# Start-up and steady-state rescheduling of the group-norm and depthwise-conv kernel: load and statistics order, norm arithmetic, and the Pool halo copy

A Trainium2 kernel in raw Bass, reviewed for correctness before it was run.

## The reference

~~~python
import numpy as np
import jax
import jax.numpy as jnp
def _softmax(x, axis=-1):
    return jax.nn.softmax(x, axis=axis)
def _gelu(x):
    return jax.nn.gelu(x, approximate=True)
def _silu(x):
    return jax.nn.silu(x)
def _sigmoid(x):
    return jax.nn.sigmoid(x)
def _layernorm(x, axis=-1, eps=1e-5):
    m = jnp.mean(x, axis=axis, keepdims=True)
    v = jnp.var(x, axis=axis, keepdims=True)
    return (x - m) / jnp.sqrt(v + eps)
def _scatter_add(tgt, idx, src, axis=0):
    return tgt.at[idx].add(src)
def _segment_sum(src, seg, n):
    return jax.ops.segment_sum(src, seg, n)
kernel_name = 'mk_conv_preact_d1_conv_nchw384_6276e6'
def setup_inputs(seed: int = 0):
    np.random.seed(seed)
    _w = jnp.asarray
    def _rec_inputs():
        import jax
        import jax.numpy as jnp
        _gk = jax.random.key(seed)
        x = -0.0001476 + 0.9999 * jax.random.normal(jax.random.fold_in(_gk, 1), (32, 384, 56, 56), jnp.float32)
        return x
    x = _rec_inputs()
    def _L0_conv_setup():
        import jax, jax.numpy as jnp
        import numpy as np
        C = 384
        def dwconv(x, w, pad_h, pad_w, stride=(1, 1)):
            return jax.lax.conv_general_dilated(x, w, window_strides=stride, padding=((pad_h, pad_h), (pad_w, pad_w)), dimension_numbers=('NCHW', 'OIHW', 'NCHW'), feature_group_count=C)
        key = jax.random.key(seed)
        ks = jax.random.split(key, 12)
        f = lambda k, shape: jax.random.normal(k, shape, dtype=jnp.float32) * 0.05
        return {'x': jax.random.normal(ks[0], (32, C, 56, 56), dtype=jnp.float32), 'w77': f(ks[1], (C, 1, 7, 7)), 'b77': f(ks[2], (C,)), 'w53': f(ks[3], (C, 1, 5, 3)), 'b53': f(ks[4], (C,)), 'w35': f(ks[5], (C, 1, 3, 5)), 'b35': f(ks[6], (C,)), 'w7w': f(ks[7], (C, 1, 1, 7)), 'w7h': f(ks[8], (C, 1, 7, 1)), 'w5w': f(ks[9], (C, 1, 1, 5)), 'w5h': f(ks[10], (C, 1, 5, 1))}
    _L0_conv_all = _L0_conv_setup()
    _L0_conv_in = {k: v for k, v in _L0_conv_all.items() if k in ('w77', 'b77', 'w53', 'b53', 'w35', 'b35', 'w7w', 'w7h', 'w5w', 'w5h', )}
    del _L0_conv_all
    return {
        "x": x,
        "L0_conv_w77": _L0_conv_in["w77"],
        "L0_conv_b77": _L0_conv_in["b77"],
        "L0_conv_w53": _L0_conv_in["w53"],
        "L0_conv_b53": _L0_conv_in["b53"],
        "L0_conv_w35": _L0_conv_in["w35"],
        "L0_conv_b35": _L0_conv_in["b35"],
        "L0_conv_w7w": _L0_conv_in["w7w"],
        "L0_conv_w7h": _L0_conv_in["w7h"],
        "L0_conv_w5w": _L0_conv_in["w5w"],
        "L0_conv_w5h": _L0_conv_in["w5h"],
    }
def reference(x, L0_conv_w77, L0_conv_b77, L0_conv_w53, L0_conv_b53, L0_conv_w35, L0_conv_b35, L0_conv_w7w, L0_conv_w7h, L0_conv_w5w, L0_conv_w5h):
    import jax
    import jax.numpy as jnp
    def _L0_conv_ref(x, w77, b77, w53, b53, w35, b35, w7w, w7h, w5w, w5h):
        import jax, jax.numpy as jnp
        import numpy as np
        C = 384
        def dwconv(x, w, pad_h, pad_w, stride=(1, 1)):
            return jax.lax.conv_general_dilated(x, w, window_strides=stride, padding=((pad_h, pad_h), (pad_w, pad_w)), dimension_numbers=('NCHW', 'OIHW', 'NCHW'), feature_group_count=C)
        bias = (b77 + b53 + b35)[None, :, None, None]
        out = dwconv(x, w77, 3, 3) + dwconv(x, w53, 2, 1) + dwconv(x, w35, 1, 2) + dwconv(dwconv(x, w7w, 0, 3), w7h, 3, 0) + dwconv(dwconv(x, w5w, 0, 2), w5h, 2, 0) + bias
        return out
    def _gn(v, G=32, eps=1e-5):
        B_, C_, H_, W_ = v.shape
        g = v.reshape(B_, G, C_ // G, H_, W_)
        m = jnp.mean(g, axis=(2, 3, 4), keepdims=True)
        s = jnp.var(g, axis=(2, 3, 4), keepdims=True)
        return ((g - m) / jnp.sqrt(s + eps)).reshape(v.shape)
    def _ln_c(v, eps=1e-6):
        m = jnp.mean(v, axis=1, keepdims=True)
        s = jnp.var(v, axis=1, keepdims=True)
        return (v - m) / jnp.sqrt(s + eps)
    def _ln_t(v, eps=1e-5):
        m = jnp.mean(v, axis=-1, keepdims=True)
        s = jnp.var(v, axis=-1, keepdims=True)
        return (v - m) / jnp.sqrt(s + eps)
    def _to_tokens(v):
        B_, C_, H_, W_ = v.shape
        return v.reshape(B_, C_, H_ * W_).transpose(0, 2, 1)
    def _from_tokens(t, like):
        B_, C_, H_, W_ = like.shape
        return t.transpose(0, 2, 1).reshape(B_, C_, H_, W_)
    x = x + _L0_conv_ref(_gn(x), L0_conv_w77, L0_conv_b77, L0_conv_w53, L0_conv_b53, L0_conv_w35, L0_conv_b35, L0_conv_w7w, L0_conv_w7h, L0_conv_w5w, L0_conv_w5h)
    return x
_drawn_inputs = setup_inputs
def setup_inputs(seed=0):
    import zlib
    import numpy as np
    out = dict(_drawn_inputs(seed))
    spreads = {}
    factors = {'L0_conv_w7w': 3.654, 'L0_conv_w7h': 3.761, 'L0_conv_w5w': 4.756, 'L0_conv_w5h': 4.898}
    for name, (base, spread) in spreads.items():
        noise = np.random.default_rng([zlib.crc32(name.encode()), seed]).standard_normal(out[name].shape)
        drawn = base * np.exp(spread * noise) if base else spread * noise
        out[name] = jnp.asarray(drawn.astype(out[name].dtype))
    for name, factor in factors.items():
        out[name] = (out[name] * factor).astype(out[name].dtype)
    return out
~~~

## The kernel before

This version passed the check below.

~~~python
import concourse.bass as bass
from concourse import mybir
from contextlib import ExitStack
def kernel_body(nc: bass.Bass, x, w77, b77, w53, b53, w35, b35, w7w, w7h, w5w, w5h, out):
    fp32 = mybir.dt.float32
    fp16 = mybir.dt.float16
    ALU = mybir.AluOpType
    ACT = mybir.ActivationFunctionType
    AX = mybir.AxisListType
    B, C, H, W = x.shape
    P = 128
    GROUPS = 32
    CG = C // GROUPS
    Q = P // B
    ROWS = H // Q
    PIX = ROWS * W
    TW = 8
    NT = W // TW
    HR = ROWS // 2
    GAP = P - HR * TW
    PAD = 3
    TAPS = 2 * PAD + 1
    OW = TW + 2 * PAD
    OR = ROWS + 2 * PAD
    BAND = OR * OW
    HALF = W // 2
    BANK = 512
    SEG = 4 * TW
    HALO_AT = {(False, 0): (0, 0), (False, 1): (0, SEG), (True, 0): (P - SEG, P - SEG), (True, 1): (P - SEG, P - 2 * SEG)}
    CB = C // P
    CHUNK = 4
    NCH = CG // CHUNK
    LOAD_AT = (5, 6, 7, 8)
    XRING = 4
    STAT = 448
    NSTAT = CG * PIX // STAT
    PER_STEP = 2
    EARLY = 7
    N_EARLY = (CG - EARLY) * PER_STEP
    LATE = (NSTAT - N_EARLY) // PER_STEP
    VAR_AT = LATE + 3
    MATS_AT = {8: (1, 0), 0: (0, 1), 4: (0, 2)}
    EPS = 1e-5
    XSCALE = 256.0
    KSCALE = 16384.0
    taps_strip = nc.dram_tensor("taps_strip", [C * 2 * BAND + BAND], fp16, kind="Internal").ap()
    chan_dram = nc.dram_tensor("chan_dram", [2, C], fp32, kind="Internal").ap()
    stats_dram = nc.dram_tensor("stats_dram", [P, 3], fp32, kind="Internal").ap()
    ctx = ExitStack()
    with ctx:
        def sb(name, shape, dt):
            return ctx.enter_context(nc.sbuf_tensor(name, shape, dt))
        def sem(name):
            return ctx.enter_context(nc.semaphore(name))
        xin = sb("xin", [P, XRING, CG, PIX], fp32)
        xnorm = sb("xnorm", [P, 3, NT * P], fp32)
        xT = sb("xT", [P, 2, 2, NT * P], fp16)
        halo = sb("halo", [P, 2, NT * P], fp16)
        band = sb("band", [P, CG, 2, BAND], fp16)
        edge = sb("edge", [P, CG, 2, 2, PAD * OW], fp16)
        y = sb("y", [P, 2, PIX], fp32)
        chan = sb("chan", [P, 2, C], fp32)
        norm = sb("norm", [P, 2, 2], fp32)
        bns = sb("bns", [P, NSTAT, 6], fp32)
        triple = sb("triple", [P, 3], fp32)
        quad = sb("quad", [P, Q, 3], fp32)
        mv = sb("mv", [P, 2], fp32)
        tmp = sb("tmp", [P, 4], fp32)
        root = sb("root", [P, 1], fp32)
        pace = sb("pace", [P, 1], fp32)
        ones = sb("ones", [P, NT], fp16)
        ident = sb("ident", [P, P], fp32)
        k77 = sb("k77", [P, CB, TAPS, TAPS], fp32)
        k53 = sb("k53", [P, CB, 5, 3], fp32)
        k35 = sb("k35", [P, CB, 3, 5], fp32)
        k7w = sb("k7w", [P, CB, 7], fp32)
        k7h = sb("k7h", [P, CB, 7], fp32)
        k5w = sb("k5w", [P, CB, 5], fp32)
        k5h = sb("k5h", [P, CB, 5], fp32)
        tail = sb("tail", [1, BAND], fp16)
        bia = sb("bia", [P, 3, CB], fp32)
        outer7 = sb("outer7", [P, CB, 7, 7], fp32)
        outer5 = sb("outer5", [P, CB, 5, 5], fp32)
        kabs = sb("kabs", [P, CB, TAPS * TAPS], fp32)
        kmax = sb("kmax", [P, CB], fp32)
        krec = sb("krec", [P, CB], fp32)
        chcol = sb("chcol", [P, 2, CB], fp32)
        strip = sb("strip", [P, CB, 2, BAND], fp16)
        tps = ctx.enter_context(nc.psum_tensor("tps", [P, 2, 2 * BANK], fp32))
        cps = ctx.enter_context(nc.psum_tensor("cps", [P, 2, 2, BANK], fp32))
        weights_loaded = sem("weights_loaded")
        strip_zeroed = sem("strip_zeroed")
        ident_zeroed = sem("ident_zeroed")
        ident_ready = sem("ident_ready")
        setup_step = sem("setup_step")
        strip_ready = sem("strip_ready")
        chcol_ready = sem("chcol_ready")
        strip_saved = sem("strip_saved")
        chan_saved = sem("chan_saved")
        chan_loaded = sem("chan_loaded")
        x_loaded = [sem(f"x_loaded{q}") for q in range(Q)]
        x_stored = [sem(f"x_stored{k}") for k in range(NCH)]
        band_loaded = [sem(f"band_loaded{k}") for k in range(NCH)]
        triple_ready = sem("triple_ready")
        triple_saved = sem("triple_saved")
        quad_loaded = sem("quad_loaded")
        stat_step = sem("stat_step")
        var_ready = sem("var_ready")
        root_ready = sem("root_ready")
        norm_ready = sem("norm_ready")
        xnorm_ready = sem("xnorm_ready")
        transposed = sem("transposed")
        lo_ready = sem("lo_ready")
        conv_done = sem("conv_done")
        y_ready = sem("y_ready")
        sum_done = sem("sum_done")
        hi_ready = sem("hi_ready")
        halo_zeroed = sem("halo_zeroed")
        edge_zeroed = sem("edge_zeroed")
        band_zeroed = sem("band_zeroed")
        xnorm_zeroed = sem("xnorm_zeroed")
        halo_above = sem("halo_above")
        halo_rest = sem("halo_rest")
        edge_ready = sem("edge_ready")
        N_STAT_STEPS = 8
        def x_block(dram, g, q, k, chunk):
            return bass.AP(dram.tensor, (g * CG + k) * H * W + q * PIX,
                           [[C * H * W, B], [H * W, chunk], [1, PIX]])
        def x_slot(g, q, k, chunk):
            return xin[q * B:(q + 1) * B, bass.ds(g % XRING, 1), k:k + chunk, :]
        def halo_copy(slot, part, below):
            src_p, dst_p = HALO_AT[below, part]
            dst = halo[dst_p:dst_p + SEG, slot, :].rearrange("p (t c) -> p t c", c=P)
            src = xT[src_p:src_p + SEG, slot, part, :].rearrange("p (t c) -> p t c", c=P)
            return (dst[:, :, 0:P - B], src[:, :, B:P]) if below else (dst[:, :, B:P], src[:, :, 0:P - B])
        block = ctx.enter_context(nc.Block())
        @block.sync
        def _(sp):
            small = [(k77[:, :, :, :], w77, 49), (k53[:, :, :, :], w53, 15), (k35[:, :, :, :], w35, 15),
                     (k7w[:, :, :], w7w, 7), (k7h[:, :, :], w7h, 7), (k5w[:, :, :], w5w, 5), (k5h[:, :, :], w5h, 5),
                     (bia[:, 0, :], b77, 1), (bia[:, 1, :], b53, 1), (bia[:, 2, :], b35, 1)]
            for dst, src, n in small:
                sp.dma_start(dst, bass.AP(src.tensor, 0, [[CB * n, P], [1, CB * n]])).then_inc(weights_loaded, 16)
            sp.wait_ge(strip_ready, 1)
            sp.wait_ge(strip_zeroed, 1)
            sp.dma_start(bass.AP(taps_strip.tensor, 0, [[CB * 2 * BAND, P], [1, CB * 2 * BAND]]),
                         strip[:, :, :, :]).then_inc(strip_saved, 16)
            sp.dma_start(bass.AP(taps_strip.tensor, C * 2 * BAND, [[BAND, 1], [1, BAND]]),
                         tail[:, :]).then_inc(strip_saved, 16)
            def load_band(g, k):
                n = CHUNK * 2 * BAND
                dst = band[:, k * CHUNK:(k + 1) * CHUNK, :, :].rearrange("p c a n -> p (c a n)")
                base = (g * CG + k * CHUNK) * 2 * BAND
                for p0, h0, rows in ((0, 0, HR), (GAP, HR, HR)):
                    sp.dma_start(dst[p0:p0 + rows * TW, :],
                                 bass.AP(taps_strip.tensor, base + h0 * OW,
                                         [[OW, rows], [1, TW], [1, n]])).then_inc(band_loaded[k], 16)
            def share_triples(g):
                sp.wait_ge(triple_ready, g + 1)
                sp.dma_start(bass.AP(stats_dram.tensor, 0, [[3, Q], [3 * Q, B], [1, 3]]),
                             triple[:, :]).then_inc(triple_saved, 16)
            def fetch_quads(g):
                sp.wait_ge(triple_saved, (g + 1) * 16)
                sp.dma_start(quad[:, :, :].rearrange("p q v -> p (q v)"),
                             bass.AP(stats_dram.tensor, 0, [[0, Q], [3 * Q, B], [1, 3 * Q]])).then_inc(quad_loaded, 16)
            def store(g, k):
                sp.wait_ge(sum_done, g * CG + (k + 1) * CHUNK + 2)
                for q in (0, 2, 1, 3):
                    sp.dma_start(x_block(out, g, q, k * CHUNK, CHUNK), x_slot(g, q, k * CHUNK, CHUNK)).then_inc(x_stored[k], 16)
            sp.wait_ge(strip_saved, 32)
            sp.wait_ge(band_zeroed, 1)
            for k in range(NCH):
                load_band(0, k)
            share_triples(0)
            fetch_quads(0)
            def steps(g, first):
                for k in range(NCH):
                    sp.wait_ge(conv_done, g * CG + (k + 1) * CHUNK + 2)
                    sp.wait_ge(band_loaded[k], (g + 1) * 32)
                    load_band(g + 1, k)
                    if not first:
                        sp.wait_ge(x_stored[k], g * (16 * Q))
                    store(g, k)
                    if k == 0:
                        share_triples(g + 1)
                        fetch_quads(g + 1)
            steps(0, True)
            with sp.Fori(1, GROUPS - 1) as g:
                steps(g, False)
            for k in range(NCH):
                sp.wait_ge(x_stored[k], (GROUPS - 1) * (16 * Q))
                store(GROUPS - 1, k)
            for k in range(NCH):
                sp.wait_ge(x_stored[k], GROUPS * (16 * Q))
        @block.gpsimd
        def _(pool):
            nc.gpsimd.memset(ident[:, :], 0.0).then_inc(ident_zeroed, 1)
            nc.gpsimd.memset(tail[:, :], 0.0)
            nc.gpsimd.memset(strip[:, :, :, :], 0.0).then_inc(strip_zeroed, 1)
            pool.wait_ge(ident_zeroed, 1)
            nc.gpsimd.affine_select(out=ident[:, :], in_=ident[:, :], compare_op=ALU.not_equal, fill=1.0,
                                    base=0, pattern=[[-1, P]], channel_multiplier=1).then_inc(ident_ready, 1)
            nc.gpsimd.memset(band[:, :, :, :], 0.0).then_inc(band_zeroed, 1)
            nc.gpsimd.memset(xnorm[:, :, :], 0.0).then_inc(xnorm_zeroed, 1)
            nc.gpsimd.memset(ones[:, :], 1.0)
            nc.gpsimd.memset(halo[:, :, :], 0.0).then_inc(halo_zeroed, 1)
            nc.gpsimd.memset(edge[:, :, :, :, :], 0.0).then_inc(edge_zeroed, 1)
            nc.gpsimd.memset(y[:, 1, 0:1], 0.0).then_inc(conv_done, 2)
            pool.wait_ge(halo_zeroed, 1)
            nc.gpsimd.memset(y[:, 0, 0:1], 0.0).then_inc(sum_done, 2)
            def from_above(n, slot):
                pool.wait_ge(hi_ready, n + 1)
                dst, src = halo_copy(slot, 0, False)
                one = ones[0:SEG, :].unsqueeze(2).to_broadcast([SEG, NT, P - B])
                nc.gpsimd.tensor_tensor(dst, src, one, ALU.mult).then_inc(halo_above, 1)
            def steps(g, last):
                for i in range(CG):
                    n = g * CG + i
                    if i + 1 < CG or not last:
                        from_above(n + 1, (i + 1) % 2)
                    pool.wait_ge(y_ready, n + 3)
                    xs = xin[:, bass.ds(g % XRING, 1), i, :].rearrange("p a n -> p (a n)")
                    nc.gpsimd.tensor_tensor(xs, xs, y[:, i % 2, :], ALU.add).then_inc(sum_done, 1)
            from_above(0, 0)
            with pool.Fori(0, GROUPS - 1) as g:
                steps(g, False)
            steps(GROUPS - 1, True)
        @block.scalar
        def _(act):
            def load(g, q, k, chunk):
                act.dma_start(x_slot(g, q, k, chunk), x_block(x, g, q, k, chunk)).then_inc(x_loaded[q], 16)
            def normalise(g, i, slot):
                xs = xin[:, bass.ds(g % XRING, 1), i, :].rearrange("p a (h t w) -> p (a t) h w", h=ROWS, w=TW)
                nrm = norm[:, bass.ds(g % 2, 1), :].rearrange("p a n -> p (a n)")
                tiles = xnorm[:, slot, ::-1]
                tiles = bass.AP(tiles.tensor, tiles.offset, [tiles.ap[0], [-P, NT], [-GAP, 2], [-1, HR * TW]])
                nc.scalar.activation(tiles, xs, ACT.Identity, bias=nrm[:, 1:2],
                                     scale=nrm[:, 0:1]).then_inc(xnorm_ready, 1)
            def high(slot):
                nc.scalar.activation(xT[:, slot, 0, :], tps[:, slot, 0:NT * P], ACT.Copy).then_inc(hi_ready, 1)
            for k in range(0, CG, CHUNK):
                for q in (0, 2, 1, 3):
                    if k:
                        act.wait_ge(x_loaded[q], 16 * (k // CHUNK))
                    load(0, q, k, CHUNK)
            for q in (0, 2, 1, 3):
                act.wait_ge(x_loaded[q], 16 * NCH)
                load(1, q, 0, CG)
            act.wait_ge(chcol_ready, 1)
            act.dma_start(bass.AP(chan_dram.tensor, 0, [[CB, P], [C, 2], [1, CB]]), chcol[:, :, :]).then_inc(chan_saved, 16)
            def standard_deviation(g):
                act.wait_ge(var_ready, g + 1)
                nc.scalar.activation(root[:, :], tmp[:, 0:1], ACT.Sqrt).then_inc(root_ready, 1)
            act.wait_ge(chan_saved, 16)
            act.dma_start(chan[:, :, :], bass.AP(chan_dram.tensor, 0, [[0, P], [1, 2 * C]])).then_inc(chan_loaded, 16)
            standard_deviation(0)
            act.wait_ge(norm_ready, 1)
            act.wait_ge(xnorm_zeroed, 1)
            act.wait_ge(transposed, 3)
            normalise(0, 0, 0)
            normalise(0, 1, 1)
            act.wait_ge(transposed, 4)
            act.wait_ge(conv_done, 2)
            high(0)
            act.wait_ge(chan_loaded, 16)
            def load_ahead(g, q):
                act.wait_ge(x_loaded[q], (g - 1 + NCH) * 16)
                load(g, q, 0, CG)
            def steps(g, last):
                for i in range(CG):
                    n = g * CG + i
                    if type(g) is int and g == 0:
                        if i < Q:
                            load_ahead(2, i)
                        elif i >= CG - Q:
                            load_ahead(3, i - (CG - Q))
                    elif i in LOAD_AT and not (type(g) is int and g + 3 >= GROUPS):
                        if i == LOAD_AT[0]:
                            for k in range(NCH):
                                act.wait_ge(x_stored[k], g * (16 * Q))
                        load_ahead(g + 3, LOAD_AT.index(i))
                    if i + 1 < CG or not last:
                        act.wait_ge(transposed, n + 5)
                        act.wait_ge(conv_done, n + 2)
                        high((i + 1) % 2)
                    if i + 2 < CG or not last:
                        act.wait_ge(transposed, n + 3)
                        if i + 2 < CG:
                            normalise(g, i + 2, (i + 2) % 3)
                        else:
                            act.wait_ge(norm_ready, g + 2)
                            normalise(g + 1, i + 2 - CG, (i + 2) % 3)
                    act.wait_ge(conv_done, n + 3)
                    act.wait_ge(sum_done, n + 1)
                    nc.scalar.activation(y[:, i % 2, :].rearrange("p (h a w) -> p a h w", h=ROWS, w=HALF),
                                         cps[:, i % 2, :, 0:ROWS * HALF].rearrange("p a (h w) -> p a h w", w=HALF),
                                         ACT.Identity, bias=chan[:, 1, bass.ds(n, 1)],
                                         scale=chan[:, 0, bass.ds(n, 1)]).then_inc(y_ready, 1)
                    if not last and i == VAR_AT:
                        standard_deviation(g + 1)
            steps(0, False)
            with act.Fori(1, GROUPS - 3) as g:
                steps(g, False)
            for g in range(GROUPS - 3, GROUPS):
                steps(g, g == GROUPS - 1)
        @block.vector
        def _(dve):
            done = [0]
            def link(ins):
                done[0] += 1
                ins.then_inc(setup_step, 1)
                dve.wait_ge(setup_step, done[0])
            nc.vector.memset(tmp[:, 0:1], 0.0).then_inc(lo_ready, 2)
            nc.vector.memset(tmp[:, 1:2], 0.0).then_inc(y_ready, 2)
            nc.vector.memset(tmp[:, 2:3], 0.0).then_inc(transposed, 3)
            link(nc.vector.memset(triple[:, 0:1], 1.0))
            dve.wait_ge(weights_loaded, 160)
            nc.vector.tensor_tensor(outer7[:, :, :, :], k7h[:, :, :].unsqueeze(3).to_broadcast([P, CB, 7, 7]),
                                    k7w[:, :, :].unsqueeze(2).to_broadcast([P, CB, 7, 7]), ALU.mult)
            link(nc.vector.tensor_tensor(outer5[:, :, :, :], k5h[:, :, :].unsqueeze(3).to_broadcast([P, CB, 5, 5]),
                                         k5w[:, :, :].unsqueeze(2).to_broadcast([P, CB, 5, 5]), ALU.mult))
            link(nc.vector.tensor_tensor(k77[:, :, 1:6, 2:5], k77[:, :, 1:6, 2:5], k53[:, :, :, :], ALU.add))
            link(nc.vector.tensor_tensor(k77[:, :, 2:5, 1:6], k77[:, :, 2:5, 1:6], k35[:, :, :, :], ALU.add))
            link(nc.vector.tensor_tensor(k77[:, :, :, :], k77[:, :, :, :], outer7[:, :, :, :], ALU.add))
            link(nc.vector.tensor_tensor(k77[:, :, 1:6, 1:6], k77[:, :, 1:6, 1:6], outer5[:, :, :, :], ALU.add))
            flat = k77[:, :, :, :].rearrange("p c a b -> p c (a b)")
            link(nc.vector.scalar_tensor_tensor(out=kabs[:, :, :], in0=flat, scalar=-1.0, in1=flat, op0=ALU.mult, op1=ALU.max))
            link(nc.vector.tensor_reduce(kmax[:, :], kabs[:, :, :], AX.X, ALU.max))
            link(nc.vector.tensor_scalar(kmax[:, :], kmax[:, :], 1e-30, None, ALU.max))
            link(nc.vector.reciprocal(krec[:, :], kmax[:, :]))
            link(nc.vector.tensor_scalar(krec[:, :], krec[:, :], KSCALE, None, ALU.mult))
            link(nc.vector.tensor_tensor(kabs[:, :, :], flat, krec[:, :].unsqueeze(2).to_broadcast([P, CB, 49]), ALU.mult))
            dve.wait_ge(strip_zeroed, 1)
            hi, lo = [strip[:, :, part, :].rearrange("p c (a b) -> p c a b", b=OW)[:, :, OR - TAPS:, OW - TAPS:]
                      for part in range(2)]
            scaled = kabs[:, :, :].rearrange("p c (a b) -> p c a b", b=TAPS)
            link(nc.vector.tensor_copy(hi, scaled))
            nc.vector.tensor_tensor(lo, scaled, hi, ALU.subtract).then_inc(strip_ready, 1)
            nc.vector.tensor_scalar(chcol[:, 0, :], kmax[:, :], 1.0 / (KSCALE * XSCALE), None, ALU.mult)
            link(nc.vector.tensor_tensor(bia[:, 0, :], bia[:, 0, :], bia[:, 1, :], ALU.add))
            nc.vector.tensor_tensor(chcol[:, 1, :], bia[:, 0, :], bia[:, 2, :], ALU.add).then_inc(chcol_ready, 1)
            def statistics(g, s):
                if type(g) is int and g == 0:
                    if s * STAT % (CHUNK * PIX) == 0:
                        for q in range(Q):
                            dve.wait_ge(x_loaded[q], 16 * (s * STAT // (CHUNK * PIX) + 1))
                elif s == 0:
                    for q in range(Q):
                        dve.wait_ge(x_loaded[q], (g + NCH) * 16)
                xg = xin[:, bass.ds(g % XRING, 1), :, :].rearrange("p a c n -> p (a c n)")
                return nc.vector.bn_stats(bns[:, s, :], xg[:, s * STAT:(s + 1) * STAT])
            def aggregate(g):
                dve.wait_ge(stat_step, N_STAT_STEPS * g + 1)
                nc.vector.memset(pace[:, :], 0.0)
                nc.vector.bn_aggr(triple[:, 1:3], bns[:, :, :].rearrange("p s v -> p (s v)")).then_inc(triple_ready, 1)
            ve, r0, u = tmp[:, 0:1], tmp[:, 1:2], tmp[:, 2:3]
            def variance(g):
                dve.wait_ge(quad_loaded, (g + 1) * 16)
                nc.vector.memset(pace[:, :], 0.0)
                nc.vector.bn_aggr(mv[:, :], quad[:, :, :].rearrange("p q v -> p (q v)")).then_inc(stat_step, 1)
                dve.wait_ge(stat_step, N_STAT_STEPS * g + 2)
                nc.vector.tensor_scalar(ve, mv[:, 1:2], EPS, None, ALU.add).then_inc(var_ready, 1)
            def finish_norm(g):
                step = N_STAT_STEPS * g + 2
                nrm = norm[:, bass.ds(g % 2, 1), :].rearrange("p a n -> p (a n)")
                dve.wait_ge(root_ready, g + 1)
                nc.vector.reciprocal(r0, root[:, :]).then_inc(stat_step, 1)
                dve.wait_ge(stat_step, step + 1)
                nc.vector.tensor_tensor(u, r0, r0, ALU.mult).then_inc(stat_step, 1)
                dve.wait_ge(stat_step, step + 2)
                nc.vector.tensor_tensor(u, u, ve, ALU.mult).then_inc(stat_step, 1)
                dve.wait_ge(stat_step, step + 3)
                nc.vector.tensor_scalar(u, u, -0.5 * XSCALE, 1.5 * XSCALE, ALU.mult, ALU.add).then_inc(stat_step, 1)
                dve.wait_ge(stat_step, step + 4)
                nc.vector.tensor_tensor(nrm[:, 0:1], r0, u, ALU.mult).then_inc(stat_step, 1)
                dve.wait_ge(stat_step, step + 5)
                nc.vector.tensor_tensor(u, mv[:, 0:1], nrm[:, 0:1], ALU.mult).then_inc(stat_step, 1)
                dve.wait_ge(stat_step, step + 6)
                nc.vector.tensor_scalar(nrm[:, 1:2], u, -1.0, None, ALU.mult).then_inc(norm_ready, 1)
            def low(n, slot):
                dve.wait_ge(hi_ready, n + 1)
                nc.vector.tensor_tensor(xT[:, slot, 1, :], tps[:, slot, 0:NT * P], xT[:, slot, 0, :],
                                        ALU.subtract).then_inc(lo_ready, 1)
            def halo_parts(n, slot):
                dst, src = halo_copy(slot, 0, True)
                nc.vector.tensor_copy(dst, src)
                dve.wait_ge(lo_ready, n + 3)
                dst, src = halo_copy(slot, 1, False)
                nc.vector.tensor_copy(dst, src)
                dst, src = halo_copy(slot, 1, True)
                nc.vector.tensor_copy(dst, src).then_inc(halo_rest, 1)
            def edge_matrices(g, k):
                dve.wait_ge(band_loaded[k], (g + 1) * 32)
                if not (type(g) is int and g == 0):
                    dve.wait_ge(conv_done, (g - 1) * CG + (k + 1) * CHUNK + 2)
                ch = slice(k * CHUNK, (k + 1) * CHUNK)
                top = (PAD + ROWS) * OW
                for below, m0 in ((False, top), (True, 0)):
                    src_p, lo_p = HALO_AT[below, 1]
                    m = band[src_p:src_p + SEG, ch, :, m0:m0 + PAD * OW]
                    nc.vector.tensor_copy(edge[src_p:src_p + SEG, ch, :, int(below), :], m)
                    ins = nc.vector.tensor_copy(edge[lo_p:lo_p + SEG, ch, 0, int(below), :], m[:, :, 0, :])
                ins.then_inc(edge_ready, 1)
            for s in range(NSTAT):
                last = statistics(0, s)
            last.then_inc(stat_step, 1)
            aggregate(0)
            variance(0)
            finish_norm(0)
            dve.wait_ge(edge_zeroed, 1)
            edge_matrices(0, 0)
            low(0, 0)
            dve.wait_ge(halo_zeroed, 1)
            halo_parts(0, 0)
            def steps(g):
                first = type(g) is int and g == 0
                more = [not (type(g) is int and g + ahead >= GROUPS) for ahead in range(3)]
                for i in range(CG):
                    if i == VAR_AT + 1 and more[1]:
                        finish_norm(g + 1)
                    if i + 1 < CG or more[1]:
                        low(g * CG + i + 1, (i + 1) % 2)
                        halo_parts(g * CG + i + 1, (i + 1) % 2)
                    if i in MATS_AT and more[MATS_AT[i][0]]:
                        edge_matrices(g + MATS_AT[i][0], MATS_AT[i][1])
                    if i == VAR_AT and more[1]:
                        variance(g + 1)
                    if i <= LATE and more[1]:
                        n = NSTAT // LATE if first else PER_STEP
                        start = i * n + (0 if first else N_EARLY)
                        for s in range(start, min(start + n, NSTAT)):
                            last = statistics(g + 1, s)
                        if i == LATE:
                            last.then_inc(stat_step, 1)
                            dve.wait_ge(triple_saved, (g + 1) * 16)
                            aggregate(g + 1)
                    if i >= EARLY and more[2]:
                        if i == EARLY:
                            dve.wait_ge(triple_ready, g + 2)
                        for s in range((i - EARLY) * PER_STEP, (i - EARLY + 1) * PER_STEP):
                            statistics(g + 2, s)
            steps(0)
            with dve.Fori(1, GROUPS - 2) as g:
                steps(g)
            steps(GROUPS - 2)
            steps(GROUPS - 1)
        @block.tensor
        def _(pe):
            def transpose(n, xslot, slot):
                pe.wait_ge(xnorm_ready, n + 1)
                pe.wait_ge(lo_ready, n + 1)
                for t in range(NT):
                    last = nc.tensor.transpose(tps[:, slot, t * P:(t + 1) * P],
                                               xnorm[:, xslot, t * P:(t + 1) * P], ident[:, :])
                last.then_inc(transposed, 1)
            spans = []
            for t in range(NT):
                reach = W - (t + 1) * TW - PAD
                for half in range(2):
                    lo, hi = max(reach, half * HALF), min(reach + OW, (half + 1) * HALF)
                    if lo < hi:
                        spans.append((t, half, lo - half * HALF, hi - lo, lo - reach))
            def convolve(n, i):
                slot = i % 2
                pe.wait_ge(hi_ready, n + 1)
                pe.wait_ge(y_ready, n + 1)
                started = set()
                for xpart, kpart in ((0, 0), (0, 1), (1, 0)):
                    if xpart == 1:
                        pe.wait_ge(lo_ready, n + 3)
                    mat = band[:, i, kpart, :].rearrange("p (h w) -> p h w", w=OW)[:, PAD:PAD + ROWS, :]
                    for t, half, col, cols, off in spans:
                        dst = cps[:, slot, half, 0:ROWS * HALF].rearrange("p (h w) -> p h w", w=HALF)
                        nc.tensor.matmul(dst[:, :, col:col + cols], xT[:, slot, xpart, t * P:(t + 1) * P],
                                         mat[:, :, off:off + cols], start=half not in started, stop=False,
                                         skip_group_check=True)
                        started.add(half)
                pe.wait_ge(halo_above, n + 1)
                pe.wait_ge(halo_rest, n + 1)
                for kpart in range(2):
                    mat = edge[:, i, kpart, :, :].rearrange("p e (h w) -> p e h w", w=OW)
                    for j, (t, half, col, cols, off) in enumerate(spans):
                        dst = cps[:, slot, half, col:col + cols]
                        dst = bass.AP(dst.tensor, dst.offset,
                                      [dst.ap[0], [(ROWS - PAD) * HALF, 2], [HALF, PAD], [1, cols]])
                        stop = kpart == 1 and not any(s[1] == half for s in spans[j + 1:])
                        last = nc.tensor.matmul(dst, halo[:, slot, t * P:(t + 1) * P], mat[:, :, :, off:off + cols],
                                                start=False, stop=stop, skip_group_check=True)
                last.then_inc(conv_done, 1)
            pe.wait_ge(ident_ready, 1)
            pe.wait_ge(transposed, 3)
            transpose(0, 0, 0)
            def steps(g, last_group):
                for i in range(CG):
                    n = g * CG + i
                    if i + 1 < CG or not last_group:
                        transpose(n + 1, (i + 1) % 3, (i + 1) % 2)
                    if i % CHUNK == 0:
                        pe.wait_ge(band_loaded[i // CHUNK], (g + 1) * 32)
                        pe.wait_ge(edge_ready, g * NCH + i // CHUNK + 1)
                    convolve(n, i)
            with pe.Fori(0, GROUPS - 1) as g:
                steps(g, False)
            steps(GROUPS - 1, True)
_INS = ['x', 'L0_conv_w77', 'L0_conv_b77', 'L0_conv_w53', 'L0_conv_b53', 'L0_conv_w35', 'L0_conv_b35',
        'L0_conv_w7w', 'L0_conv_w7h', 'L0_conv_w5w', 'L0_conv_w5h']
def kernel(**inputs):
    import numpy as _np
    import concourse.bacc as _bacc
    from concourse import mybir as _mybir
    from concourse.bass_utils import run_bass_kernel_spmd as _run
    nc = _bacc.Bacc("TRN2", target_bir_lowering=False, num_devices=1)
    arrays, args = {}, []
    for name in _INS:
        a = _np.asarray(inputs[name])
        if a.ndim == 4 and name != 'x':
            a = a[:, :, ::-1, ::-1]
        a = _np.ascontiguousarray(a)
        arrays[f"in_{name}_dram"] = a
        args.append(nc.dram_tensor(f"in_{name}_dram", a.shape, _mybir.dt.from_np(a.dtype), kind="ExternalInput").ap())
    shape = arrays["in_x_dram"].shape
    args.append(nc.dram_tensor("out_0_dram", shape, _mybir.dt.float32, kind="ExternalOutput").ap())
    kernel_body(nc, *args)
    r = _run(nc, [arrays], core_ids=[0])
    return r.results[0]["out_0_dram"]
~~~

## The change

The change shortens the start of the kernel and takes work off the critical path of each group. Statistics of the first chunk of group 0 run before the weight preparation. The group-0 triples are shared ahead of the later band loads, and most of the group-1 loads wait until the quads have arrived. The Newton step of the norm is fused from seven instructions to five with `scalar_tensor_tensor` and moves behind the `low` and halo work of its step, while the prefetch of x moves to the last four steps of a group. The halo copy on Pool becomes a plain `tensor_copy` behind a tiny pacing instruction, so the `ones` tile goes away.

~~~diff
--- before.py
+++ after.py
@@ -29,9 +29,9 @@
     HALO_AT = {(False, 0): (0, 0), (False, 1): (0, SEG), (True, 0): (P - SEG, P - SEG), (True, 1): (P - SEG, P - 2 * SEG)}
     CB = C // P
     CHUNK = 4
     NCH = CG // CHUNK
-    LOAD_AT = (5, 6, 7, 8)
+    LOAD_AT = (8, 9, 10, 11)
     XRING = 4
     STAT = 448
     NSTAT = CG * PIX // STAT
     PER_STEP = 2
@@ -67,9 +67,10 @@
         mv = sb("mv", [P, 2], fp32)
         tmp = sb("tmp", [P, 4], fp32)
         root = sb("root", [P, 1], fp32)
         pace = sb("pace", [P, 1], fp32)
-        ones = sb("ones", [P, NT], fp16)
+        pool_zero = sb("pool_zero", [P, 1], fp32)
+        pool_pace = sb("pool_pace", [P, 1], fp32)
         ident = sb("ident", [P, P], fp32)
         k77 = sb("k77", [P, CB, TAPS, TAPS], fp32)
         k53 = sb("k53", [P, CB, 5, 3], fp32)
         k35 = sb("k35", [P, CB, 3, 5], fp32)
@@ -120,10 +121,11 @@
         band_zeroed = sem("band_zeroed")
         xnorm_zeroed = sem("xnorm_zeroed")
         halo_above = sem("halo_above")
         halo_rest = sem("halo_rest")
+        pool_zeroed = sem("pool_zeroed")
         edge_ready = sem("edge_ready")
-        N_STAT_STEPS = 8
+        N_STAT_STEPS = 6
         def x_block(dram, g, q, k, chunk):
             return bass.AP(dram.tensor, (g * CG + k) * H * W + q * PIX,
                            [[C * H * W, B], [H * W, chunk], [1, PIX]])
         def x_slot(g, q, k, chunk):
@@ -168,12 +170,13 @@
                 for q in (0, 2, 1, 3):
                     sp.dma_start(x_block(out, g, q, k * CHUNK, CHUNK), x_slot(g, q, k * CHUNK, CHUNK)).then_inc(x_stored[k], 16)
             sp.wait_ge(strip_saved, 32)
             sp.wait_ge(band_zeroed, 1)
-            for k in range(NCH):
-                load_band(0, k)
+            load_band(0, 0)
             share_triples(0)
             fetch_quads(0)
+            for k in range(1, NCH):
+                load_band(0, k)
             def steps(g, first):
                 for k in range(NCH):
                     sp.wait_ge(conv_done, g * CG + (k + 1) * CHUNK + 2)
                     sp.wait_ge(band_loaded[k], (g + 1) * 32)
@@ -201,19 +204,20 @@
             nc.gpsimd.affine_select(out=ident[:, :], in_=ident[:, :], compare_op=ALU.not_equal, fill=1.0,
                                     base=0, pattern=[[-1, P]], channel_multiplier=1).then_inc(ident_ready, 1)
             nc.gpsimd.memset(band[:, :, :, :], 0.0).then_inc(band_zeroed, 1)
             nc.gpsimd.memset(xnorm[:, :, :], 0.0).then_inc(xnorm_zeroed, 1)
-            nc.gpsimd.memset(ones[:, :], 1.0)
+            nc.gpsimd.memset(pool_zero[:, :], 0.0).then_inc(pool_zeroed, 1)
             nc.gpsimd.memset(halo[:, :, :], 0.0).then_inc(halo_zeroed, 1)
             nc.gpsimd.memset(edge[:, :, :, :, :], 0.0).then_inc(edge_zeroed, 1)
             nc.gpsimd.memset(y[:, 1, 0:1], 0.0).then_inc(conv_done, 2)
             pool.wait_ge(halo_zeroed, 1)
+            pool.wait_ge(pool_zeroed, 1)
             nc.gpsimd.memset(y[:, 0, 0:1], 0.0).then_inc(sum_done, 2)
             def from_above(n, slot):
                 pool.wait_ge(hi_ready, n + 1)
+                nc.gpsimd.tensor_tensor(pool_pace[:, :], pool_zero[:, :], pool_zero[:, :], ALU.add)
                 dst, src = halo_copy(slot, 0, False)
-                one = ones[0:SEG, :].unsqueeze(2).to_broadcast([SEG, NT, P - B])
-                nc.gpsimd.tensor_tensor(dst, src, one, ALU.mult).then_inc(halo_above, 1)
+                nc.gpsimd.tensor_copy(dst, src).then_inc(halo_above, 1)
             def steps(g, last):
                 for i in range(CG):
                     n = g * CG + i
                     if i + 1 < CG or not last:
@@ -242,18 +246,21 @@
                 for q in (0, 2, 1, 3):
                     if k:
                         act.wait_ge(x_loaded[q], 16 * (k // CHUNK))
                     load(0, q, k, CHUNK)
-            for q in (0, 2, 1, 3):
-                act.wait_ge(x_loaded[q], 16 * NCH)
-                load(1, q, 0, CG)
+            act.wait_ge(x_loaded[0], 16 * NCH)
+            load(1, 0, 0, CG)
             act.wait_ge(chcol_ready, 1)
             act.dma_start(bass.AP(chan_dram.tensor, 0, [[CB, P], [C, 2], [1, CB]]), chcol[:, :, :]).then_inc(chan_saved, 16)
             def standard_deviation(g):
                 act.wait_ge(var_ready, g + 1)
                 nc.scalar.activation(root[:, :], tmp[:, 0:1], ACT.Sqrt).then_inc(root_ready, 1)
             act.wait_ge(chan_saved, 16)
             act.dma_start(chan[:, :, :], bass.AP(chan_dram.tensor, 0, [[0, P], [1, 2 * C]])).then_inc(chan_loaded, 16)
+            act.wait_ge(quad_loaded, 16)
+            for q in range(1, Q):
+                act.wait_ge(x_loaded[q], 16 * NCH)
+                load(1, q, 0, CG)
             standard_deviation(0)
             act.wait_ge(norm_ready, 1)
             act.wait_ge(xnorm_zeroed, 1)
             act.wait_ge(transposed, 3)
@@ -313,8 +320,21 @@
             nc.vector.memset(tmp[:, 0:1], 0.0).then_inc(lo_ready, 2)
             nc.vector.memset(tmp[:, 1:2], 0.0).then_inc(y_ready, 2)
             nc.vector.memset(tmp[:, 2:3], 0.0).then_inc(transposed, 3)
             link(nc.vector.memset(triple[:, 0:1], 1.0))
+            def statistics(g, s):
+                if type(g) is int and g == 0:
+                    if s * STAT % (CHUNK * PIX) == 0:
+                        for q in range(Q):
+                            dve.wait_ge(x_loaded[q], 16 * (s * STAT // (CHUNK * PIX) + 1))
+                elif s == 0:
+                    for q in range(Q):
+                        dve.wait_ge(x_loaded[q], (g + NCH) * 16)
+                xg = xin[:, bass.ds(g % XRING, 1), :, :].rearrange("p a c n -> p (a c n)")
+                return nc.vector.bn_stats(bns[:, s, :], xg[:, s * STAT:(s + 1) * STAT])
+            FIRST = CHUNK * PIX // STAT
+            for s in range(FIRST):
+                statistics(0, s)
             dve.wait_ge(weights_loaded, 160)
             nc.vector.tensor_tensor(outer7[:, :, :, :], k7h[:, :, :].unsqueeze(3).to_broadcast([P, CB, 7, 7]),
                                     k7w[:, :, :].unsqueeze(2).to_broadcast([P, CB, 7, 7]), ALU.mult)
             link(nc.vector.tensor_tensor(outer5[:, :, :, :], k5h[:, :, :].unsqueeze(3).to_broadcast([P, CB, 5, 5]),
@@ -338,18 +358,8 @@
             nc.vector.tensor_tensor(lo, scaled, hi, ALU.subtract).then_inc(strip_ready, 1)
             nc.vector.tensor_scalar(chcol[:, 0, :], kmax[:, :], 1.0 / (KSCALE * XSCALE), None, ALU.mult)
             link(nc.vector.tensor_tensor(bia[:, 0, :], bia[:, 0, :], bia[:, 1, :], ALU.add))
             nc.vector.tensor_tensor(chcol[:, 1, :], bia[:, 0, :], bia[:, 2, :], ALU.add).then_inc(chcol_ready, 1)
-            def statistics(g, s):
-                if type(g) is int and g == 0:
-                    if s * STAT % (CHUNK * PIX) == 0:
-                        for q in range(Q):
-                            dve.wait_ge(x_loaded[q], 16 * (s * STAT // (CHUNK * PIX) + 1))
-                elif s == 0:
-                    for q in range(Q):
-                        dve.wait_ge(x_loaded[q], (g + NCH) * 16)
-                xg = xin[:, bass.ds(g % XRING, 1), :, :].rearrange("p a c n -> p (a c n)")
-                return nc.vector.bn_stats(bns[:, s, :], xg[:, s * STAT:(s + 1) * STAT])
             def aggregate(g):
                 dve.wait_ge(stat_step, N_STAT_STEPS * g + 1)
                 nc.vector.memset(pace[:, :], 0.0)
                 nc.vector.bn_aggr(triple[:, 1:3], bns[:, :, :].rearrange("p s v -> p (s v)")).then_inc(triple_ready, 1)
@@ -365,31 +375,28 @@
                 nrm = norm[:, bass.ds(g % 2, 1), :].rearrange("p a n -> p (a n)")
                 dve.wait_ge(root_ready, g + 1)
                 nc.vector.reciprocal(r0, root[:, :]).then_inc(stat_step, 1)
                 dve.wait_ge(stat_step, step + 1)
-                nc.vector.tensor_tensor(u, r0, r0, ALU.mult).then_inc(stat_step, 1)
+                nc.vector.scalar_tensor_tensor(out=u, in0=r0, scalar=ve, in1=r0, op0=ALU.mult, op1=ALU.mult).then_inc(stat_step, 1)
                 dve.wait_ge(stat_step, step + 2)
-                nc.vector.tensor_tensor(u, u, ve, ALU.mult).then_inc(stat_step, 1)
+                nc.vector.tensor_scalar(u, u, -0.5 * XSCALE, 1.5 * XSCALE, ALU.mult, ALU.add).then_inc(stat_step, 1)
                 dve.wait_ge(stat_step, step + 3)
-                nc.vector.tensor_scalar(u, u, -0.5 * XSCALE, 1.5 * XSCALE, ALU.mult, ALU.add).then_inc(stat_step, 1)
+                nc.vector.tensor_tensor(nrm[:, 0:1], r0, u, ALU.mult).then_inc(stat_step, 1)
                 dve.wait_ge(stat_step, step + 4)
-                nc.vector.tensor_tensor(nrm[:, 0:1], r0, u, ALU.mult).then_inc(stat_step, 1)
-                dve.wait_ge(stat_step, step + 5)
-                nc.vector.tensor_tensor(u, mv[:, 0:1], nrm[:, 0:1], ALU.mult).then_inc(stat_step, 1)
-                dve.wait_ge(stat_step, step + 6)
-                nc.vector.tensor_scalar(nrm[:, 1:2], u, -1.0, None, ALU.mult).then_inc(norm_ready, 1)
+                nc.vector.scalar_tensor_tensor(out=nrm[:, 1:2], in0=mv[:, 0:1], scalar=-1.0, in1=nrm[:, 0:1],
+                                               op0=ALU.mult, op1=ALU.mult).then_inc(norm_ready, 1)
             def low(n, slot):
                 dve.wait_ge(hi_ready, n + 1)
                 nc.vector.tensor_tensor(xT[:, slot, 1, :], tps[:, slot, 0:NT * P], xT[:, slot, 0, :],
                                         ALU.subtract).then_inc(lo_ready, 1)
             def halo_parts(n, slot):
                 dst, src = halo_copy(slot, 0, True)
                 nc.vector.tensor_copy(dst, src)
                 dve.wait_ge(lo_ready, n + 3)
-                dst, src = halo_copy(slot, 1, False)
-                nc.vector.tensor_copy(dst, src)
-                dst, src = halo_copy(slot, 1, True)
-                nc.vector.tensor_copy(dst, src).then_inc(halo_rest, 1)
+                for below in (False, True):
+                    dst, src = halo_copy(slot, 1, below)
+                    ins = nc.vector.tensor_copy(dst, src)
+                ins.then_inc(halo_rest, 1)
             def edge_matrices(g, k):
                 dve.wait_ge(band_loaded[k], (g + 1) * 32)
                 if not (type(g) is int and g == 0):
                     dve.wait_ge(conv_done, (g - 1) * CG + (k + 1) * CHUNK + 2)
@@ -400,9 +407,9 @@
                     m = band[src_p:src_p + SEG, ch, :, m0:m0 + PAD * OW]
                     nc.vector.tensor_copy(edge[src_p:src_p + SEG, ch, :, int(below), :], m)
                     ins = nc.vector.tensor_copy(edge[lo_p:lo_p + SEG, ch, 0, int(below), :], m[:, :, 0, :])
                 ins.then_inc(edge_ready, 1)
-            for s in range(NSTAT):
+            for s in range(FIRST, NSTAT):
                 last = statistics(0, s)
             last.then_inc(stat_step, 1)
             aggregate(0)
             variance(0)
@@ -415,20 +422,20 @@
             def steps(g):
                 first = type(g) is int and g == 0
                 more = [not (type(g) is int and g + ahead >= GROUPS) for ahead in range(3)]
                 for i in range(CG):
-                    if i == VAR_AT + 1 and more[1]:
-                        finish_norm(g + 1)
                     if i + 1 < CG or more[1]:
                         low(g * CG + i + 1, (i + 1) % 2)
                         halo_parts(g * CG + i + 1, (i + 1) % 2)
+                    if i == VAR_AT + 1 and more[1]:
+                        finish_norm(g + 1)
                     if i in MATS_AT and more[MATS_AT[i][0]]:
                         edge_matrices(g + MATS_AT[i][0], MATS_AT[i][1])
                     if i == VAR_AT and more[1]:
                         variance(g + 1)
-                    if i <= LATE and more[1]:
-                        n = NSTAT // LATE if first else PER_STEP
-                        start = i * n + (0 if first else N_EARLY)
+                    if first <= i <= LATE and more[1]:
+                        n = NSTAT // (LATE - 1) if first else PER_STEP
+                        start = (i - 1) * n if first else i * n + N_EARLY
                         for s in range(start, min(start + n, NSTAT)):
                             last = statistics(g + 1, s)
                         if i == LATE:
                             last.then_inc(stat_step, 1)
~~~

## The check

The check is the build for the chip, then a run in the instruction-level simulator with its race detector on. The run must end, and the outputs must be finite and agree with the reference within bounds. The ways it can end:

A. it passes
B. a data race: two accesses to the same memory (SBUF, PSUM or DRAM) that nothing orders, a PSUM bank conflict among them
C. a semaphore race: a wait that different increments can meet, or an increment or clear that is not ordered with a wait and can change what the wait sees
D. deadlock or hang: instructions wait on each other for ever, whether the build finds the cycle, the simulator stops, or the run times out
E. NaN or inf turns up in an output or on the way
F. wrong values: finite, but they differ from the reference by more than the check allows
G. a read of memory that was never written or still holds another tile's data, or an access out of bounds
H. the build refuses the kernel: no space, an operand or instruction that the hardware rules do not allow, or a check of the builder such as low-precision accumulation
I. the chip stops the program with an error

## The review, before the run

**stat_step counts.** One group now increments on the last `bn_stats` (1), the `bn_aggr` into `mv` (2), `reciprocal` (3), the first `scalar_tensor_tensor` (4), `tensor_scalar` (5) and the write of `nrm[:, 0:1]` (6). The final instruction increments `norm_ready`. That is six, matching `N_STAT_STEPS = 6`. With `step = 6g + 2`, the waits `step + 1` to `step + 4` each name the instruction just before.

**Norm arithmetic.** `(r0*ve)*r0` replaces `r0*r0*ve`, and `(mv*-1)*nrm0` replaces the negated product, so only rounding differs. `mv` is now last read by the instruction that increments `norm_ready`, which DVE does not wait on. The next `variance` overwrites `mv` only after the chain `norm_ready`, normalise, transpose, `hi_ready`, `low`, so the reuse is ordered.

**finish_norm moved after low(10).** `low` at i=9 needs ACT's `high` in step 9. That follows `standard_deviation(g+1)` at the end of step 8, which needs only DVE's `variance` at i=8. ACT first waits for `norm_ready` in step 10. No cycle.

**Statistics coverage.**
- `FIRST` = 4·784/448 = 7. Slices 0–6 wait for 16 on each `x_loaded`; slices 7 and 14 wait for 32 and 48.
- In group 0, `first <= i <= LATE` means i = 1..5. With n = 21//4 = 5 the slices are 0–4, 5–9, 10–14, 15–19 and 20.
- Later groups start at 2i+10 for i = 0..5, giving slices 10–20; slices 0–9 come from the EARLY part.
- `last` is assigned at i=5 in both cases.
- Rewriting `bns` for group 1 follows `aggregate(0)` through `triple_ready` and `quad_loaded`.

**Start-up order.** SP waits for `triple_ready` before `load_band(0, 1)` and `load_band(0, 2)`. `aggregate(0)` needs only x, the weights and Pool's `strip_zeroed`, never a band. DVE first wants `band_loaded[1]` inside its loop. ACT's new wait `quad_loaded >= 16` depends on group 0's x, whose loads ACT issued earlier. The loads of group 1 for q = 1..3 still precede `load_ahead(2, i)`, which wants 64. No cycle.

**x ring with LOAD_AT = (8..11).** Group g+3 uses the slot of g−1. At i=8 ACT waits for `g * (16 * Q)` on all three `x_stored`, so every store of g−1 has landed. Those stores do not depend on ACT's later steps. `statistics(g+2, 0)` at i=7 of group g uses loads issued at steps 8–11 of g−1, or at steps 0–3 when g is 0. Each load waits for the previous one on its own semaphore.

**Pool.** `pool_zero` is written and waited for through `pool_zeroed`. The copy keeps fp16 `[32, 7, 96]` patterns on partitions 0–31. Its source is ordered by `hi_ready`, and reuse of the halo slot by ACT's `conv_done` wait before `high`. Removing the multiply by one does not change finite values. `ones` had no other reader.

**Least trusted place.** `pool_pace` is rewritten by every `from_above` with no semaphore of its own. Calls 0 and 1 have nothing between them but Pool program order, since `hi_ready >= 2` does not depend on `halo_above`. Nobody reads this tile. Each pair of writes covers the same partitions, hence the same Q7 cores, with a copy between them. The Trainium skill's GPSIMD page describes the hazard as reading partitions another core wrote, which does not occur here. A detector that insists on semaphores for write-after-write within one engine would be the way to fail.

**Other checks.**
- The rewritten `halo_parts` loop issues the same two copies, and its last one still increments `halo_rest`.
- All new DVE inputs start at partition 0.
- SBUF use is practically unchanged, and one more semaphore fits.
- A per-partition AP as `scalar` and register-based norm slices are ordinary operands.

Chances: A 0.82, B 0.07, C 0.02, D 0.03, E 0.01, F 0.02, G 0.01, H 0.02, I 0.00.

Forecast: A.

## The result

The version failed with a data race.

~~~text
RaceCondition: Single-core race (core 0)
WRITE(pool_pace) without proper synchronization with prior op WRITE(pool_pace) which is Pool instruction #17, but this WRITE is only synchronized with Pool instructions through #15.
Prior Instruction I-376 :  PL TensorTensor wait:S[hi_ready]>=1 out=[dt.float32@pool_pace_set:[[1, 128], [1, 1]]] in=[dt.float32@pool_zero_set:[[1, 128], [1, 1]], dt.float32@pool_zero_set:[[1, 128], [1, 1]]] op=AluOpType.add 
Current Instruction I-388 :  PL TensorTensor wait:S[hi_ready]>=R[Pool_tmp_385] out=[dt.float32@pool_pace_set:[[1, 128], [1, 1]]] in=[dt.float32@pool_zero_set:[[1, 128], [1, 1]], dt.float32@pool_zero_set:[[1, 128], [1, 1]]] op=AluOpType.add 
~~~

## The repair

A later version passed the same check. Against the failing version:

~~~diff
--- before.py
+++ after.py
@@ -69,7 +69,7 @@
         root = sb("root", [P, 1], fp32)
         pace = sb("pace", [P, 1], fp32)
         pool_zero = sb("pool_zero", [P, 1], fp32)
-        pool_pace = sb("pool_pace", [P, 1], fp32)
+        pool_pace = sb("pool_pace", [P, 2], fp32)
         ident = sb("ident", [P, P], fp32)
         k77 = sb("k77", [P, CB, TAPS, TAPS], fp32)
         k53 = sb("k53", [P, CB, 5, 3], fp32)
@@ -214,7 +214,7 @@
             nc.gpsimd.memset(y[:, 0, 0:1], 0.0).then_inc(sum_done, 2)
             def from_above(n, slot):
                 pool.wait_ge(hi_ready, n + 1)
-                nc.gpsimd.tensor_tensor(pool_pace[:, :], pool_zero[:, :], pool_zero[:, :], ALU.add)
+                nc.gpsimd.tensor_tensor(pool_pace[:, slot:slot + 1], pool_zero[:, :], pool_zero[:, :], ALU.add)
                 dst, src = halo_copy(slot, 0, False)
                 nc.gpsimd.tensor_copy(dst, src).then_inc(halo_above, 1)
             def steps(g, last):
~~~

## Which parts matter

Each of these was run through the same check:

- only the part of the repair at lines 72 to 72 (from `pool_pace = sb("pool_pace", [P, 1], fp32)`) of the failing version: was refused by the build ("AssertionError: tensor_tensor free size mismatch: AP[0] has 2 elements per partition, AP[1] has 1 elements per partition /   line 530, in kernel: kernel_body(nc, *args) /   line 198, in kernel_body: @block.gpsimd")
- only the part of the repair at lines 217 to 217 (from `nc.gpsimd.tensor_tensor(pool_pace[:, :], pool_zero[:, :], pool_zero[:,`) of the failing version: was refused by the build ("IndexError: slice (Some(1), Some(2), None) for dimension 1 is out of range [0, 1] for [128, 1] /   line 198, in kernel_body: @block.gpsimd /   line 230, in _: steps(g, False)")

## Why

**The fault.** Every call of `from_above` writes the same single column:

`nc.gpsimd.tensor_tensor(pool_pace[:, :], pool_zero[:, :], pool_zero[:, :], ALU.add)`

The tile is `[P, 1]`, so call n+1 overwrites what call n wrote. The checker requires a semaphore path from the earlier write to the later one. Pool program order alone does not satisfy it here.

**The two writes.** The prior instruction carries `wait:S[hi_ready]>=1`. That is `from_above(0, 0)` before the loop, because the wait is `n + 1` with n = 0. The current one waits on a register value, so it lies inside `pool.Fori`. The ordering count below leaves one candidate: `from_above(1, 1)`, at g = 0, i = 0.

**What call n+1 knows.**
- It waits for `hi_ready >= n + 2`. ACT gives that increment in its step n, after `act.wait_ge(conv_done, n + 2)`.
- `conv_done` starts at 2, so this means that convolutions 0 to n−1 are done. The last of them waited for `halo_above >= n`, so calls 0 to n−1 are covered and call n is not.
- Pool's other recent wait, in its step n−1, is `y_ready >= n + 2`. It leads to convolution n−1 as well.
- The wait that would cover call n is `pool.wait_ge(y_ready, n + 3)`. It stands after `from_above(n + 1, ...)` in the step.

For n = 0, ACT's wait is `conv_done >= 2`. The start-up memset of `y[:, 1, 0:1]` alone meets it. So `hi_ready >= 2` says nothing of the first pacing write, and the tool finds that Pool is known complete only through #15 while the prior write is #17. The arithmetic holds for every consecutive pair of calls; the tool's message names the first.

**A contrast in the same kernel.** DVE's `pace` tile is also a single column written repeatedly, but waits separate its writes. `variance` waits for `quad_loaded`, which follows `triple_ready`, raised by the `bn_aggr` after the earlier memset. `aggregate` waits for a `stat_step` value that lies past the previous group's `variance`.

**The repair.** The tile becomes `[P, 2]` and the write goes to `pool_pace[:, slot:slot + 1]`. The slot equals n mod 2, since `CG` is 12 and therefore even. Each column is now rewritten only two calls later. Call n+2 waits for `hi_ready >= n + 3`, which ACT raises after `conv_done >= n + 3`. That needs convolution n, and convolution n waited for `halo_above >= n + 1`, raised by the copy just after call n's pacing write. The order needed is therefore present, so the race is removed rather than hidden. `halo` already has this two-slot rotation.

**The runs of parts.** Neither line builds alone. The wider tile with the old write is refused for a free-size mismatch, and the slice on the one-column tile is out of range. They are one change, and these two runs say nothing about the race itself.

**What has no part in it.** The rest of the change stayed unaltered in the version that passed: the load order, `LOAD_AT`, the fused norm steps, `N_STAT_STEPS`, the moved `finish_norm`, the statistics slices and the plain `tensor_copy`.

**Not settled.** How the tool numbers Pool instructions is not shown, so which instruction #15 is remains an inference. Whether the pacing write is needed at all, or whether a semaphore of its own would serve, was not run.

## On a chip

Probably only the checker objects. By the code nobody reads `pool_pace` and every write stores 0 + 0. The Trainium skill's GPSIMD page describes a hazard where one Q7 core reads partitions that a different core wrote, whereas here each core rewrites its own partitions. No chip run is shown.

## The review in hindsight

The review found the exact place and the exact missing order: "Calls 0 and 1 have nothing between them but Pool program order, since `hi_ready >= 2` does not depend on `halo_above`." It even named the way to fail, then gave B 0.07 and forecast A.

The step that went wrong is the next one: "Nobody reads this tile. Each pair of writes covers the same partitions, hence the same Q7 cores, with a copy between them." That argues that the race is harmless on the chip, while the check asks whether a wait orders the two writes. The copy between them has no wait of its own, and no wait before the second write depends on its `halo_above` increment.

The kernel itself gave a warning. Same-engine reuse in two other places carries waits: `pool.wait_ge(ident_zeroed, 1)` stands between the memset and the `affine_select` of `ident`, and DVE's `pace` writes are separated by `quad_loaded` and `stat_step`. The review also noted that halo slot reuse is ordered by ACT's `conv_done` wait, which reaches two calls back. A one-column tile reused after one call falls outside that distance.

## What to carry to other kernels

A scratch tile that nobody reads is still memory to the race detector: here two Pool writes to it needed a semaphore path between them, and program order was not enough. When an instruction is added inside a rotating pipeline, compute how many trips back the existing waits reach, and check that its output has at least that many slots. A finding that a race is harmless on the chip does not close a suspicion about a check that runs with the race detector on.
